# A change to a kernel

A Trainium2 kernel in raw Bass. Each change is traced through the code before it is run; then its result is given, and at the end why.

## The inputs

From the reference program:

~~~python
kernel_name = 'mk_xattn_ffn_d2_seqx_r4_f1dec4'
~~~

The reference program's inputs, by name, type and shape:

~~~text
x: float32 [4, 512, 512]
ctx_1024: float32 [4, 512, 256]
L0_xattn_Wq: float32 [128, 256]
L0_xattn_bq: float32 [128]
L0_xattn_Wk: float32 [128, 256]
L0_xattn_bk: float32 [128]
L0_ffn_gate_cp: float32 [8134]
L0_ffn_up_cp: float32 [8134]
L0_ffn_down_cp: float32 [8134]
L1_xattn_in_proj_w: float32 [512, 256]
L1_xattn_conv_w: float32 [512, 1, 4]
L1_xattn_conv_b: float32 [512]
L1_xattn_x_proj_w: float32 [48, 512]
L1_xattn_dt_proj_w: float32 [512, 16]
L1_xattn_dt_proj_b: float32 [512]
L1_xattn_A_log: float32 [512, 16]
L1_xattn_D: float32 [512]
L1_ffn_gate_kernel: float32 [512, 32]
L1_ffn_gate_proj: float32 [32, 512, 192]
L1_ffn_up_proj: float32 [32, 512, 192]
L1_ffn_down_proj: float32 [32, 192, 512]
~~~

## The kernel

This version passes the check below. Parts that the changes do not touch are left out, as marked.

~~~python
from contextlib import ExitStack
import numpy as np
import concourse.bass as bass
from concourse import mybir
ds = bass.ds
F32 = mybir.dt.float32
F32R = mybir.dt.float32r
U8, I32, U32 = mybir.dt.uint8, mybir.dt.int32, mybir.dt.uint32
ALU = mybir.AluOpType
ACT = mybir.ActivationFunctionType
AX = mybir.AxisListType.X
P = 128
NB, L, D = 4, 512, 512
DC = 256
KC = D // P
LT = L // P
NT = NB * LT
DK = 128
DI, NS, R, TAPS = 512, 16, 16, 4
INTER = 2048
NE, M, TOPK = 32, 192, 8
EPS = 1e-5
NCTRL = max(16, int(INTER * D / 128.9))
GW = 2 * P
NG = INTER // GW
IPAD = INTER + L
ROW = D + NE + 1
REGION = NB * L + P
# ... lines 29 to 35 stand in the diff
    i = np.clip(np.floor(t).astype(np.int64), 0, NCTRL - 2)
    t0, ia = t[::P], i[::P]
    ib = np.minimum(ia + 1, NCTRL - 2)
    r = (NCTRL - 1.0) / (n - 1)
    cubic = 0.5 * np.array([[0, -1, 2, -1], [2, 0, -5, 3], [0, 1, 4, -3], [0, 0, -1, 1]], np.float64)
    table = np.zeros((KC, 2, 4, 4, IPAD))
    taps = np.full((KC, 2, 4, IPAD), -1, np.int64)
    for ab, ix in enumerate((ia, ib)):
        f = (t0 - ix).reshape(INTER, KC).T
        for j in range(4):
            c0, c1, c2, c3 = cubic[j]
            shifted = [c0 + c1 * f + c2 * f**2 + c3 * f**3, c1 + 2 * c2 * f + 3 * c3 * f**2, c2 + 3 * c3 * f,
                       c3 + 0 * f]
            for p in range(4):
                table[:, ab, j, p, :INTER] = shifted[p]
# ... lines 51 to 59 left out
    by_down = second.reshape(P, D, NG, 2).transpose(2, 0, 3, 1).reshape(NG, P, 2 * D)
    masks = np.zeros((NG + 2, P, KC * GW + 2 * D), np.uint8)
    masks[:NG] = np.concatenate([by_gate, by_down], 2)
    return (table.reshape(P, IPAD).astype(np.float32), taps, powers.reshape(P, KC * 2 * P).astype(np.float32), masks)
def build(nc, a):
    ctx = ExitStack()
    def dram(name, shape):
        return nc.dram_tensor(name, shape, F32).ap()
    dt_d, dtu_d, du_d, y_d = (dram(n, (NB, KC, P, L)) for n in ("dt_d", "dtu_d", "du_d", "y_d"))
    bc_d = dram("bc_d", (NB, 2 * NS, L))
    rows_d = dram("rows_d", (NE * REGION + P, ROW))
    with ctx:
        X = ctx.enter_context(nc.sbuf_tensor("X", [P, NT, D], F32))
        ident = ctx.enter_context(nc.sbuf_tensor("ident", [P, P], F32))
        negA = ctx.enter_context(nc.sbuf_tensor("negA", [P, KC, NS], F32))
        bank = [ctx.enter_context(nc.psum_tensor(f"bank{i}", [P, 512], F32)) for i in range(8)]
        block_a(nc, a, X, ident, negA, bank, dt_d, dtu_d, du_d, bc_d)
        with ExitStack() as s:
            hT = s.enter_context(nc.sbuf_tensor("hT", [P, KC, NB * L], F32))
            Rt = [s.enter_context(nc.sbuf_tensor(f"R{n}", [P, IPAD], F32)) for n in ("gate", "up", "down")]
# ... lines 80 to 86 stand in the diff
    def sb(name, shape, dt=F32):
        return s.enter_context(nc.sbuf_tensor(f"{block_name}_{name}", shape, dt))
    def sem(name):
        return s.enter_context(nc.semaphore(f"{block_name}_{name}"))
    return sb, sem
def block_a(nc, a, X, ident, negA, bank, dt_d, dtu_d, du_d, bc_d):
    with ExitStack() as s:
        sb, sem = mem(nc, s, "A")
        ctxT = sb("ctxT", [P, 2, L])
        wqT, wkT = sb("wqT", [P, 2, DK]), sb("wkT", [P, 2, DK])
        bq, bk = sb("bq", [P, 1]), sb("bk", [P, 1])
        inwT = sb("inwT", [P, 2, DI])
        convw, convb = sb("convw", [P, KC, TAPS]), sb("convb", [P, KC])
        xpT = sb("xpT", [P, KC, R + 2 * NS])
        dpT, dpb, Dp = sb("dpT", [R, DI]), sb("dpb", [P, KC]), sb("Dp", [P, KC])
        alog = sb("alog", [P, KC, NS])
        st, mv, rstd = sb("st", [P, 4, 6]), sb("mv", [P, 4, 2]), sb("rstd", [P, 4])
        xn, XT = sb("xn", [P, LT, D]), sb("XT", [P, KC, L])
# ... lines 105 to 111 left out
        ld_x, ld_w, ld_ctx = sem("ld_x"), sem("ld_w"), sem("ld_ctx")
        qk_ps, qk_sb = sem("qk_ps"), sem("qk_sb")
        in_ps, conv_seed, conv_step, conv_done, u_done = (sem(n) for n in ("in_ps", "conv_seed", "conv_step", "conv_done", "u_done"))
        passed = sem("passed")
        ln_var, ln_root = sem("ln_var"), sem("ln_root")
        ln_step, xn_done, xT_ps, xT_sb = sem("ln_step"), sem("xn_done"), sem("xT_ps"), sem("xT_sb")
        e_ps, row_max, att_exp, att_inv, att_done = (sem(n) for n in ("e_ps", "row_max", "att_exp", "att_inv", "att_done"))
        aT_ps, aT_sb, o_ps, x1_done = sem("aT_ps"), sem("aT_sb"), sem("o_ps"), sem("x1_done")
        xd_ps, xd_sb, dt_ps, dt_abs, dt_pos = (sem(n) for n in ("xd_ps", "xd_sb", "dt_ps", "dt_abs", "dt_pos"))
        sp_exp, sp_one, sp_ln, sp_fix, sp_sum, dt_done = (sem(n) for n in ("sp_exp", "sp_one", "sp_ln", "sp_fix", "sp_sum", "dt_done"))
        dtu_done, du_done, stored, negA_exp, negA_done = (sem(n) for n in ("dtu_done", "du_done", "stored", "negA_exp", "negA_done"))
        block = s.enter_context(nc.Block())
        NW = 13
        @block.sync
        def _(sp):
            for dst, name in ((ident[:, :], "ident"), (wqT[:, :, :], "wqT"), (wkT[:, :, :], "wkT"), (bq[:, :], "bq"),
# ... lines 128 to 130 left out
                sp.dma_start(dst, a[name]).then_inc(ld_w, 16)
            for b in range(NB):
                sp.dma_start(X[:, b * LT:(b + 1) * LT, :], a["x"][b].rearrange("(t p) n -> p t n", p=P)).then_inc(ld_x, 16)
            with sp.Fori(0, NB) as b:
                sp.wait_ge(in_ps, b * 4)
                sp.dma_start(ctxT[:, :, :], a["ctxT"][ds(b, 1)].rearrange("o p c l -> p (o c) l")).then_inc(ld_ctx, 16)
                for wait, dst, src in ((xd_sb, bc_d[ds(b, 1)].rearrange("o n l -> (o n) l"), xdbl[R:R + 2 * NS, :]),
                                       (dt_done, dt_d[ds(b, 1)].rearrange("o k p l -> p (o k) l"), dtv[:, :, :]),
                                       (du_done, du_d[ds(b, 1)].rearrange("o k p l -> p (o k) l"), du[:, :, :]),
                                       (dtu_done, dtu_d[ds(b, 1)].rearrange("o k p l -> p (o k) l"), dtu[:, :, :])):
                    sp.wait_ge(wait, b + 1)
                    sp.dma_start(dst, src).then_inc(stored, 16)
            sp.wait_ge(stored, NB * 64)
        @block.tensor
        def _(pe):
            pe.wait_ge(ld_w, 16 * NW)
            with pe.Fori(0, NB) as b:
                pe.wait_ge(ld_ctx, b * 16 + 16)
                for n, w in enumerate((wqT, wkT)):
                    for c in range(2):
                        mm = pe.matmul(bank[n][:, :], w[:, c, :], ctxT[:, c, :], start=c == 0, stop=c == 1)
                    mm.then_inc(qk_ps, 1)
                for e in range(KC):
                    for c in range(2):
                        mm = pe.matmul(bank[2 + e][:, :], inwT[:, c, e * P:(e + 1) * P], ctxT[:, c, :], start=c == 0, stop=c == 1)
                    mm.then_inc(in_ps, 1)
                pe.wait_ge(xn_done, b * 4 + 4)
                for k in range(KC):
                    if k == 2:
                        pe.wait_ge(qk_sb, b * 2 + 2)
                    for t in range(LT):
                        mm = pe.transpose(bank[(6 + k) % 8][:, t * P:(t + 1) * P], xn[:, t, k * P:(k + 1) * P], ident[:, :])
                    mm.then_inc(xT_ps, 1)
# ... lines 164 to 167 left out
                pe.wait_ge(xT_sb, b * 4 + 4)
                for k in range(KC):
                    mm = pe.matmul(bank[6][0:R + 2 * NS, :], xpT[:, k, :], u[:, k, :], start=k == 0, stop=k == KC - 1)
                mm.then_inc(xd_ps, 1)
# ... lines 172 to 175 left out
                for k in range(KC):
                    for m in range(4):
                        mm = pe.transpose(bank[2 + k][:, m * P:(m + 1) * P], att[:, m, k * P:(k + 1) * P], ident[:, :])
                    mm.then_inc(aT_ps, 1)
# ... lines 180 to 182 left out
                for t in range(LT):
                    for k in range(KC):
                        mm = pe.matmul(bank[(7, 0, 1, 6)[t]][:, :], XT[:, k, t * P:(t + 1) * P], attT[:, k, :], start=k == 0, stop=k == KC - 1)
                    mm.then_inc(o_ps, 1)
                pe.wait_ge(x1_done, b * 4 + 4)
        @block.scalar
        def _(act):
            act.wait_ge(ld_w, 16 * NW)
            act.activation(alog[:, :, :], alog[:, :, :], ACT.Exp).then_inc(negA_exp, 1)
            with act.Fori(0, NB) as b:
# ... lines 193 to 201 left out
                for k in range(2):
                    act.wait_ge(xT_ps, b * 4 + k + 1)
                    act.activation(XT[:, k, :], bank[6 + k][:, :], ACT.Copy).then_inc(xT_sb, 1)
# ... lines 205 to 209 left out
                for k in range(2, 4):
                    act.wait_ge(xT_ps, b * 4 + k + 1)
                    act.activation(XT[:, k, :], bank[k - 2][:, :], ACT.Copy).then_inc(xT_sb, 1)
# ... lines 213 to 229 left out
        def _(v):
            v.wait_ge(negA_exp, 1)
            v.tensor_scalar(negA[:, :, :], alog[:, :, :], -1.0, None, ALU.mult).then_inc(negA_done, 1)
            v.wait_ge(ld_x, 16 * NB)
            with v.Fori(0, NB) as b:
                for t in range(LT):
                    i = v.bn_stats(st[:, t, :], X[:, ds(b * LT + t, 1), :])
                i.then_inc(ln_step, 1)
                v.wait_ge(ln_step, b * 3 + 1)
                v.sem_inc(passed)
# ... lines 240 to 243 left out
                v.tensor_scalar(rstd[:, :], mv[:, :, 1], EPS, None, ALU.add).then_inc(ln_var, 1)
# ... lines 245 to 247 left out
                for t in range(LT):
                    v.tensor_scalar(xn[:, t, :], X[:, ds(b * LT + t, 1), :].rearrange("p o n -> p (o n)"), mv[:, t, 0:1], rstd[:, t:t + 1],
                                    ALU.subtract, ALU.mult).then_inc(xn_done, 1)
                for e in range(KC):
                    v.wait_ge(conv_seed, b * 4 + e + 1)
                    for j in range(1, TAPS):
                        i = v.scalar_tensor_tensor(out=conv[:, e, j:], in0=bank[2 + e][:, 0:L - j],
                                                   scalar=convw[:, e, TAPS - 1 - j:TAPS - j], in1=conv[:, e, j:],
                                                   op0=ALU.mult, op1=ALU.add)
# ... lines 257 to 266 left out
                for k in range(KC):
                    i = v.tensor_scalar(du[:, k, :], u[:, k, :], Dp[:, k:k + 1], None, ALU.mult)
# ... lines 269 to 272 left out
                for m in range(4):
                    v.tensor_scalar(att[:, m, :], att[:, m, :], rinv[:, m:m + 1], None, ALU.mult).then_inc(att_done, 1)
                for k in range(KC):
                    v.wait_ge(dt_abs, b * 4 + k + 1)
                    v.tensor_scalar(pos[:, k, :], bank[(7, 0, 1, 6)[k]][:, :], dpb[:, k:k + 1], 0.0, ALU.add, ALU.max).then_inc(dt_pos, 1)
# ... lines 278 to 282 left out
                v.scalar_tensor_tensor(out=ex[:, :, :], in0=one[:, :, :], scalar=-1.0, in1=ex[:, :, :], op0=ALU.add, op1=ALU.subtract).then_inc(sp_fix, 1)
# ... lines 284 to 287 left out
                v.tensor_tensor(dtv[:, :, :], pos[:, :, :], ln[:, :, :], ALU.add).then_inc(dt_done, 1)
                for t in range(LT):
                    v.wait_ge(o_ps, b * 4 + t + 1)
                    v.tensor_tensor(X[:, ds(b * LT + t, 1), :].rearrange("p o n -> p (o n)"), bank[(7, 0, 1, 6)[t]][:, :],
                                    X[:, ds(b * LT + t, 1), :].rearrange("p o n -> p (o n)"), ALU.add).then_inc(x1_done, 1)
        @block.gpsimd
        def _(g):
            with g.Fori(0, NB) as b:
# ... lines 296 to 298 left out
                g.sem_inc(passed)
                g.tensor_scalar(one[:, :, :], ex[:, :, :], 1.0, None, ALU.add).then_inc(sp_one, 1)
# ... lines 301 to 303 left out
                g.tensor_tensor(dtu[:, :, :], dtv[:, :, :], u[:, :, :], ALU.mult).then_inc(dtu_done, 1)
def ln_statistics(v, X, st, mv, rstd, stats, root, n):
# ... lines 306 to 313 left out
    v.tensor_scalar(rstd[:, :], mv[:, :, 1], EPS, None, ALU.add).then_inc(stats, 1)
# ... lines 315 to 323 left out
def block_b0(nc, a, X, ident, bank, hT, Rt, powers):
    with ExitStack() as s:
        sb, sem = mem(nc, s, "B0")
        table = sb("table", [P, IPAD])
        st, mv, rstd, xn = sb("st", [P, NT, 6]), sb("mv", [P, NT, 2]), sb("rstd", [P, NT]), sb("xn", [P, 2, D])
        stats, root = sem("stats"), sem("root")
        ld, ln_step, xn_done, tr, hT_done, r_done = (sem(n) for n in ("ld", "ln_step", "xn_done", "tr", "hT_done", "r_done"))
# ... lines 331 to 339 left out
        def _(g):
            g.wait_ge(ld, 16 * 14)
            for n in range(3):
                g.tensor_tensor(Rt[n][:, :], Rt[n][:, :], table[:, :], ALU.mult).then_inc(r_done, 1)
# ... lines 344 to 352 left out
        def _(pe):
            with pe.Fori(0, NT // 2) as pair:
                for j in range(2):
                    pe.wait_ge(xn_done, pair * 2 + j + 1)
                    pe.wait_ge(hT_done, pair * 2)
                    for k in range(KC):
                        mm = pe.transpose(bank[j][:, k * P:(k + 1) * P], xn[:, j, k * P:(k + 1) * P], ident[:, :])
                    mm.then_inc(tr, 1)
        @block.scalar
        def _(act):
            ln_root(act, rstd, stats, root, 0)
            with act.Fori(0, NT // 2) as pair:
                for j in range(2):
                    act.wait_ge(tr, pair * 2 + j + 1)
                    act.activation(hT[:, :, ds((pair * 2 + j) * P, P)], bank[j][:, :].rearrange("p (k l) -> p k l", k=KC), ACT.Copy).then_inc(hT_done, 1)
def block_b(nc, a, X, negA, bank, hT, Rt, powers, dt_d, dtu_d, du_d, bc_d, y_d):
    with ExitStack() as s:
        sb, sem = mem(nc, s, "B")
# ... lines 371 to 383 left out
        ld_dt, ld_yac = sem("ld_dt"), sem("ld_yac")
        ld_bc, ld_msk = [sem(f"ld_bc{i}") for i in range(2)], [sem(f"ld_msk{i}") for i in range(2)]
        g_ps, u_ps, sil_done, inter_done, y_ps, add_done = (sem(n) for n in ("g_ps", "u_ps", "sil_done", "inter_done", "y_ps", "add_done"))
        passed = sem("passed")
        w_ps, w_first, w_done = sem("w_ps"), sem("w_first"), sem("w_done")
        dA_done, dBu_done, s_done, prod_done, yac_done, stored = (sem(n) for n in ("dA_done", "dBu_done", "s_done", "prod_done", "yac_done", "stored"))
# ... lines 390 to 399 left out
        UNITS = unit_order()
        COUNT = {k: n for n, k in enumerate(sorted(UNITS))}
        @block.sync
        def _(sp):
            sp.dma_start(words[0][:, :], a["masks"][0]).then_inc(ld_msk[0], 16)
            with sp.Fori(0, NB) as b:
                sp.wait_ge(s_done, b * IT)
                sp.dma_start(dtv[:, :, :], dt_d[ds(b, 1)].rearrange("o k p l -> p (o k) l")).then_inc(ld_dt, 16)
                sp.dma_start(dtu[:, :, :], dtu_d[ds(b, 1)].rearrange("o k p l -> p (o k) l")).then_inc(ld_dt, 16)
                for j in range(8):
# ... lines 410 to 413 left out
                    for m, t in ((0, Bb), (NS, Cb)):
                        src = bc_d[ds(b, 1), m + 2 * j:m + 2 * j + 2, :].rearrange("o n l -> o (n l)").broadcast_to([P, 2 * L])
                        sp.dma_start(t[j % 2][:, :, :].rearrange("p n l -> p (n l)"), src).then_inc(ld_bc[j % 2], 16)
                    if j == 0:
                        sp.wait_ge(stored, b * 16)
                        sp.dma_start(yac[:, :, :], du_d[ds(b, 1)].rearrange("o k p l -> p (o k) l")).then_inc(ld_yac, 16)
                        sp.wait_ge(w_done, b * 2 * NU + NU)
                        sp.dma_start(words[1][:, :], a["masks"][ds(b * 2 + 1, 1)].rearrange("o p n -> (o p) n")).then_inc(ld_msk[1], 16)
                    if j == 4:
                        sp.dma_start(words[0][:, :], a["masks"][ds(b * 2 + 2, 1)].rearrange("o p n -> (o p) n")).then_inc(ld_msk[0], 16)
                sp.wait_ge(yac_done, b * IT + IT)
                sp.dma_start(y_d[ds(b, 1)].rearrange("o k p l -> p (o k) l"), yac[:, :, :]).then_inc(stored, 16)
            sp.wait_ge(stored, NB * 16)
        def pe_unit(pe, unit, buf, b, done):
            pe.wait_ge(w_done, done)
            col = b * L + buf * GW if buf else b * L
            for ab, ps in enumerate((WA, WB)):
                if unit < 4:
                    for c in range(2):
                        cc = 2 * (unit % 2) + c
                        mm = pe.matmul(ps[:, c * GW:(c + 1) * GW], powers[:, cc, ab, :], Rt[unit // 2][:, ds(col, GW)], start=True, stop=True)
                else:
                    mm = pe.matmul(ps[:, :], powers[:, 2 * buf + unit - 4, ab, :], Rt[2][:, ds(b, D, 4)], start=True, stop=True)
            mm.then_inc(w_ps, 1)
        def act_unit(act, unit, buf, n):
            act.wait_ge(w_ps, n + 1)
            act.activation(w_unit(unit, buf), WA[:, :], ACT.Copy).then_inc(w_first, 1)
        def dve_unit(v, unit, buf, n, masks):
            v.wait_ge(ld_msk[buf], masks)
            v.wait_ge(w_first, n + 1)
            v.sem_inc(passed)
            m = msk[buf][:, (unit % 2) * 2 * GW:(unit % 2 + 1) * 2 * GW] if unit < 4 else msk[buf][:, 4 * GW + (unit - 4) * D:4 * GW + (unit - 3) * D]
            v.copy_predicated(w_unit(unit, buf), m, WB[:, :]).then_inc(w_done, 1)
        @block.tensor
        def _(pe):
            for unit in range(NU):
                pe_unit(pe, unit, 0, 0, unit)
            with pe.Fori(0, NB) as b:
                def w_slot(j, pos):
                    if (j, pos) in UNITS:
                        buf, unit = UNITS[(j, pos)]
                        n = NU + COUNT[(j, pos)]
                        pe_unit(pe, unit, buf, b if buf else b + 1, b * 2 * NU + n)
                def gate_up(j, ch):
                    q = 2 * j + ch
                    w, tb = j // 4, j % 4
                    pe.wait_ge(inter_done, b * 16 + max(q - 1, 0))
                    for ps, W, done in ((G[ch], Wg[w], g_ps), (U[ch], Wu[w], u_ps)):
                        for k in range(KC):
                            mm = pe.matmul(ps[:, :], W[:, k, ch * P:(ch + 1) * P], hT[:, k, tb * L:(tb + 1) * L], start=k == 0, stop=k == KC - 1)
                        mm.then_inc(done, 1)
                def down(j):
                    w = j // 4
                    pe.wait_ge(inter_done, b * 16 + 2 * j + 2)
                    for t in range(LT):
                        n = 4 * j + t
                        pe.wait_ge(add_done, b * 32 + max(n - 1, 0))
                        for ch in range(2):
                            mm = pe.matmul(Yb[t % 2][:, :], inter[j % 2][:, ch, t * P:(t + 1) * P], Wd[w][:, ch, :], start=ch == 0, stop=ch == 1)
                        mm.then_inc(y_ps, 1)
# ... lines 474 to 484 left out
        def _(act):
            for unit in range(NU):
                act_unit(act, unit, 0, unit)
            with act.Fori(0, NB) as b:
                def silu(j, ch):
                    q = 2 * j + ch
                    act.wait_ge(g_ps, b * 16 + q + 1)
                    act.wait_ge(inter_done, b * 16 + max(q - 1, 0))
                    act.activation(sil[ch][:, :], G[ch][:, :], ACT.Silu).then_inc(sil_done, 1)
# ... lines 494 to 498 left out
                for j in range(8):
                    for pos in range(2):
                        if (j, pos) in UNITS:
                            buf, unit = UNITS[(j, pos)]
# ... lines 503 to 507 left out
        def _(v):
            for unit in range(NU):
                dve_unit(v, unit, 0, unit, 16)
            with v.Fori(0, NB) as b:
                def mult(j, ch):
# ... lines 513 to 515 left out
                    if j >= 2:
                        v.wait_ge(y_ps, b * 32 + 4 * (j - 1))
                    else:
                        v.wait_ge(y_ps, b * 32)
                    v.tensor_tensor(inter[j % 2][:, ch, :], U[ch][:, :], sil[ch][:, :], ALU.mult).then_inc(inter_done, 1)
                def add(j, t):
                    v.wait_ge(y_ps, b * 32 + 4 * j + t + 1)
                    x = X[:, (j % 4) * LT + t, :]
                    v.tensor_tensor(x, Yb[t % 2][:, :], x, ALU.add).then_inc(add_done, 1)
                def drive(j, i):
# ... lines 526 to 529 left out
                    v.tensor_tensor(dBu[:, n % NR, :], dtu[:, i % 4, :], Bb[j % 2][:, i // 4, :], ALU.mult).then_inc(dBu_done, 1)
                def scan(n):
# ... lines 532 to 534 left out
                    v.tensor_tensor_scan(S[:, n % NR, :], dA[:, n % NR, :], dBu[:, n % NR, :], 0.0, ALU.mult, ALU.add).then_inc(s_done, 1)
                v.wait_ge(ld_dt, b * 32 + 32)
                for j in range(8):
                    for i in range(8):
# ... lines 539 to 547 left out
                        if i in (0, 4) and (j, i // 4) in UNITS:
                            buf, unit = UNITS[(j, i // 4)]
                            dve_unit(v, unit, buf, b * 2 * NU + NU + COUNT[(j, i // 4)], b * 16 + (16 if buf else 32))
                scan(IT - 1)
                mult(7, 1)
                for t in range(LT):
                    add(7, t)
        @block.gpsimd
        def _(g):
            with g.Fori(0, NB) as b:
                def weigh(n):
                    j, i = n // 8, n % 8
                    if i == 0:
                        g.wait_ge(ld_bc[j % 2], b * 128 + 32 * (j // 2 + 1))
                    g.wait_ge(s_done, b * IT + n + 1)
                    g.wait_ge(yac_done, b * IT + max(n - NQ + 1, 0))
                    g.tensor_tensor(prod[:, n % NQ, :], S[:, n % NR, :], Cb[j % 2][:, i // 4, :], ALU.mult).then_inc(prod_done, 1)
                def gather(n):
                    g.wait_ge(prod_done, b * IT + n + 1)
                    g.wait_ge(yac_done, b * IT + max(n - 3, 0))
                    g.tensor_tensor(yac[:, n % 4, :], yac[:, n % 4, :], prod[:, n % NQ, :], ALU.add).then_inc(yac_done, 1)
                for n in range(IT):
                    weigh(n)
# ... lines 571 to 575 left out
def block_c(nc, a, X, ident, bank, meta, y_d, rows_d):
    with ExitStack() as s:
        sb, sem = mem(nc, s, "C")
# ... lines 579 to 581 left out
        z, yg = sb("z", [P, LT, D]), sb("yg", [P, LT, L])
        gk, hT = sb("gk", [P, KC, NE]), sb("hT", [P, LT, D])
        row = [sb(f"row{i}", [P, LT, ROW]) for i in range(2)]
        tok = sb("tok", [P, NT], I32)
        before, ones = sb("before", [P, P]), sb("ones", [P, P])
# ... lines 587 to 589 left out
        where = [sb(f"where{i}", [P, LT, TOPK], I32) for i in range(2)]
        fill = sb("fill", [P, NE])
        pad = sb("pad", [P, ROW])
        incl, neg_base, tau, tau0 = sb("incl", [NE, NE]), sb("neg_base", [NE, 1]), sb("tau", [NE, NMETA]), sb("tau0", [1, NMETA])
        need_i, need_s, need, ends = sb("need_i", [NE, 1], I32), sb("need_s", [NE, 1], I32), sb("need", [NE, 1]), sb("ends", [NE, 1])
        past = sb("past", [NE, NMETA])
        ev, sc, dd, f0, f1 = (sb(n, [1, NMETA]) for n in ("ev", "sc", "dd", "f0", "f1"))
        i0, i1 = sb("i0", [1, NMETA], I32), sb("i1", [1, NMETA], I32)
        padrow = sb("padrow", [1, NE], I32)
        stats, root, ln_step, ln_var, ln_rooted = sem("stats"), sem("root"), sem("ln_step"), sem("ln_var"), sem("ln_rooted")
        ld_y, ld_c = [sem(f"ld_y{i}") for i in range(2)], sem("ld_c")
        z_in, z_done, g_done, yT_ps, x2_done, h_in, h_ps, h_sb, lg_ps = (sem(n) for n in ("z_in", "z_done", "g_done", "yT_ps", "x2_done", "h_in", "h_ps", "h_sb", "lg_ps"))
        passed = sem("passed")
        r_step, r_in, r_exp, chosen_done, rank_ps, where_done, scattered, fill_done = (
            sem(n) for n in ("r_step", "r_in", "r_exp", "chosen_done", "rank_ps", "where_done", "scattered", "fill_done"))
        fT_ps, need_done, ends_ps, past_done, meta_ps, m_step, padrow_done, stored = (
            sem(n) for n in ("fT_ps", "need_done", "ends_ps", "past_done", "meta_ps", "m_step", "padrow_done", "stored"))
        block = s.enter_context(nc.Block())
        RS = 15
        out = a["out"]
        consts = ((gk[:, :, :], "gk"), (tok[:, :], "tok"), (before[:, :], "before"), (ones[:, :], "ones"), (fill[:, :], "fill"),
                  (pad[:, 0:ROW - 1], "pad"), (pad[:, ROW - 1:ROW].bitcast(I32), "pad_tok"), (incl[:, :], "incl"),
                  (neg_base[:, :], "neg_base"), (tau[:, :], "tau"), (tau0[:, :], "tau0"))
        @block.sync
        def _(sp):
            for b in range(2):
                sp.dma_start(y[b][:, :, :], y_d[b].rearrange("k p l -> p k l")).then_inc(ld_y[b], 16)
            for dst, name in consts:
                sp.dma_start(dst, a[name]).then_inc(ld_c, 16)
            sp.wait_ge(ld_c, 16 * len(consts))
            sp.dma_start(rows_d[NE * REGION:NE * REGION + P, :], pad[:, :]).then_inc(stored, 16)
            sp.dma_start(out[NT * P:NT * P + P, :], pad[:, 0:D]).then_inc(stored, 16)
# ... lines 622 to 628 left out
            for e in range(NE):
                first = sp.value_load(padrow[0:1, e:e + 1], min_val=e * REGION, max_val=(e + 1) * REGION - P)
                sp.dma_start(rows_d[ds(first, P), :], pad[:, :]).then_inc(stored, 16)
            sp.wait_ge(stored, 16 * (2 + NB + NE))
        @block.gpsimd
        def _(g):
            with g.Fori(0, NB // 2) as pair:
                for h in range(2):
                    g.wait_ge(where_done, pair * 2 + h + 1)
                    g.sem_inc(passed)
                    for t in range(LT):
                        for k in range(TOPK):
                            g.indirect_dma_start(rows_d[:, :], bass.IndirectOffsetOnAxis(ap=where[h][:, t, k:k + 1].bitcast(U32), axis=0),
# ... lines 642 to 644 left out
        def _(v):
# ... lines 646 to 649 left out
            def batch(base, h):
                def step(i, n):
                    i.then_inc(r_step, 1)
                    v.wait_ge(r_step, base * RS + n)
                    if n in (4, 5, 13):
                        v.sem_inc(passed)
# ... lines 656 to 660 left out
                v.tensor_tensor(yg[:, :, :], y[h][:, :, :], z[:, :, :], ALU.mult).then_inc(g_done, 1)
                for t in range(LT):
                    v.wait_ge(yT_ps, base * 4 + t + 1)
                    x = X[:, ds(base * LT + t, 1), :].rearrange("p o n -> p (o n)")
                    v.tensor_tensor(x, bank[t][:, :], x, ALU.add).then_inc(x2_done, 1)
                v.wait_ge(x2_done, base * 4 + 4)
                v.sem_inc(passed)
                for t in range(LT):
                    i = v.bn_stats(st2[:, t, :], X[:, ds(base * LT + t, 1), :])
                i.then_inc(ln_step, 1)
                v.wait_ge(ln_step, base * 3 + 1)
                v.sem_inc(passed)
# ... lines 673 to 676 left out
                v.tensor_scalar(rstd2[:, :], mv2[:, :, 1], EPS, None, ALU.add).then_inc(ln_var, 1)
# ... lines 678 to 681 left out
                for t in range(LT):
                    v.tensor_scalar(row[h][:, t, 0:D], X[:, ds(base * LT + t, 1), :].rearrange("p o n -> p (o n)"), mv2[:, t, 0:1],
                                    rstd2[:, t:t + 1], ALU.subtract, ALU.mult).then_inc(h_in, 1)
                v.tensor_copy(row[h][:, :, ROW - 1:ROW].bitcast(I32), tok[:, ds(base * LT, LT)].rearrange("p (t o) -> p t o", o=1))
                v.wait_ge(lg_ps, base + 1)
                logits = bank[0][:, 0:LT * NE].rearrange("p (t e) -> p t e", t=LT)
                step(v.tensor_reduce(mx[:, :], logits, AX, ALU.max), 1)
                v.tensor_tensor(lg[:, :, :], logits, one(mx), ALU.subtract).then_inc(r_in, 1)
                v.wait_ge(r_exp, base + 1)
                step(v.tensor_reduce(sm[:, :], ex[:, :, :], AX, ALU.add), 2)
                step(v.reciprocal(inv[:, :], sm[:, :]), 3)
                step(v.tensor_tensor(pr[:, :, :], ex[:, :, :], one(inv), ALU.mult), 4)
                for t in range(LT):
                    i = v.max(top[:, t, :], pr[:, t, :])
                step(i, 5)
                for t in range(LT):
                    i = v.match_replace(rest[:, t, :], top[:, t, :], pr[:, t, :], -1.0)
                step(i, 6)
                step(v.tensor_scalar(chosen[:, :, :], rest[:, :, :], 0.0, None, ALU.is_lt), 7)
                v.sem_inc(chosen_done)
                step(v.tensor_tensor(rest[:, :, :], chosen[:, :, :], pr[:, :, :], ALU.mult), 8)
                step(v.tensor_reduce(tsum[:, :], rest[:, :, :], AX, ALU.add), 9)
                step(v.reciprocal(tinv[:, :], tsum[:, :]), 10)
                step(v.tensor_tensor(row[h][:, :, D:D + NE], rest[:, :, :], one(tinv), ALU.mult), 11)
                v.wait_ge(rank_ps, base + 1)
                ranks = bank[1][:, 0:LT * NE].rearrange("p (t e) -> p t e", t=LT)
                step(v.tensor_tensor(place[:, :, :], ranks, fill[:, :].rearrange("p (o e) -> p o e", o=1).broadcast_to([P, LT, NE]), ALU.add), 12)
                step(v.tensor_tensor(place[:, :, :], place[:, :, :], chosen[:, :, :], ALU.mult), 13)
                for t in range(LT):
                    i = v.max(top_place[:, t, :], place[:, t, :])
                step(i, 14)
                v.tensor_scalar(where[h][:, :, :], top_place[:, :, :], -1.0, None, ALU.add).then_inc(where_done, 1)
                step(v.tensor_tensor(fill[:, :], bank[2][:, 0:NE], fill[:, :], ALU.add), 15)
                v.sem_inc(fill_done)
# ... lines 716 to 718 left out
            v.tensor_scalar(padrow[:, :], fill[0:1, :], -1.0, None, ALU.add).then_inc(padrow_done, 1)
            v.wait_ge(fT_ps, 1)
            n = [0]
            def step(i):
                n[0] += 1
                i.then_inc(m_step, 1)
                v.wait_ge(m_step, n[0])
            step(v.tensor_scalar(need_i[:, :], bank[3][0:NE, 0:1], neg_base[:, 0:1], P - 1.0, ALU.add, ALU.add))
            step(v.tensor_scalar(need_s[:, :], need_i[:, :], 7, None, ALU.logical_shift_right))
            v.tensor_scalar(need[:, :], need_s[:, :], 1.0, None, ALU.max).then_inc(need_done, 1)
            v.wait_ge(ends_ps, 1)
            step(v.tensor_copy(ends[:, :], bank[4][0:NE, 0:1]))
            v.tensor_scalar(past[:, :], tau[:, :], ends[:, 0:1], None, ALU.is_ge).then_inc(past_done, 1)
            v.wait_ge(meta_ps, 1)
            step(v.tensor_copy(ev[:, :], bank[5][0:1, 0:NMETA]))
            step(v.tensor_copy(sc[:, :], bank[6][0:1, 0:NMETA]))
            step(v.tensor_tensor(dd[:, :], tau0[:, :], sc[:, :], ALU.subtract))
            step(v.tensor_scalar(f0[:, :], dd[:, :], float(P), None, ALU.mult))
            step(v.scalar_tensor_tensor(out=f1[:, :], in0=ev[:, :], scalar=float(REGION), in1=f0[:, :], op0=ALU.mult, op1=ALU.add))
            step(v.tensor_scalar(meta[:, BASE, :], f1[:, :], float(NE * REGION), None, ALU.min))
            step(v.tensor_scalar(f0[:, :], ev[:, :], float(NE - 1 - AHEAD), None, ALU.is_le))
            step(v.scalar_tensor_tensor(out=meta[:, NEW, :], in0=dd[:, :], scalar=0.0, in1=f0[:, :], op0=ALU.is_equal, op1=ALU.mult))
            step(v.tensor_scalar(meta[:, SRC, :], ev[:, :], float(AHEAD), float(NE - 1), ALU.add, ALU.min))
            step(v.tensor_scalar(i0[:, :], ev[:, :], float(AHEAD), None, ALU.add))
            step(v.tensor_scalar(meta[:, DST, :], i0[:, :], NW4 - 1, None, ALU.bitwise_and))
# ... lines 744 to 749 stand in the diff
            with act.Fori(0, NB) as b:
                act.wait_ge(z_in, b + 1)
                act.activation(z[:, :, :], z[:, :, :], ACT.Silu).then_inc(z_done, 1)
                act.wait_ge(ln_var, b + 1)
                act.activation(rstd2[:, :], rstd2[:, :], ACT.Sqrt).then_inc(ln_rooted, 1)
                for t in range(LT):
                    act.wait_ge(h_ps, b * 4 + t + 1)
                    act.activation(hT[:, t, :], bank[4 + t][:, :], ACT.Copy).then_inc(h_sb, 1)
                act.wait_ge(r_in, b + 1)
                act.activation(ex[:, :, :], lg[:, :, :], ACT.Exp).then_inc(r_exp, 1)
        @block.tensor
        def _(pe):
            pe.wait_ge(ld_c, 16 * len(consts))
            with pe.Fori(0, NB // 2) as pair:
                for h in range(2):
                    b = pair * 2 + h
                    pe.wait_ge(g_done, b + 1)
                    for t in range(LT):
                        for k in range(KC):
                            mm = pe.transpose(bank[t][:, k * P:(k + 1) * P], yg[:, k, t * P:(t + 1) * P], ident[:, :])
                        mm.then_inc(yT_ps, 1)
                    for t in range(LT):
                        pe.wait_ge(h_in, b * 4 + t + 1)
                        for k in range(KC):
                            mm = pe.transpose(bank[4 + t][:, k * P:(k + 1) * P], row[h][:, t, k * P:(k + 1) * P], ident[:, :])
                        mm.then_inc(h_ps, 1)
                    for t in range(LT):
                        pe.wait_ge(h_sb, b * 4 + t + 1)
                        for k in range(KC):
                            mm = pe.matmul(bank[0][:, t * NE:(t + 1) * NE], hT[:, t, k * P:(k + 1) * P], gk[:, k, :], start=k == 0, stop=k == KC - 1)
                    mm.then_inc(lg_ps, 1)
# ... lines 781 to 785 left out
                    for t in range(LT):
                        mm = pe.matmul(bank[2][:, 0:NE], ones[:, :], chosen[:, t, :], start=t == 0, stop=t == LT - 1)
                    mm.then_inc(rank_ps, 1)
                    pe.wait_ge(fill_done, b + 1)
            pe.transpose(bank[3][0:NE, 0:P], fill[:, :], ident[:, :]).then_inc(fT_ps, 1)
            pe.wait_ge(need_done, 1)
            pe.matmul(bank[4][0:NE, 0:1], incl[:, :], need[:, :], start=True, stop=True).then_inc(ends_ps, 1)
            pe.wait_ge(past_done, 1)
            pe.matmul(bank[5][0:1, 0:NMETA], ones[0:NE, 0:1], past[:, :], start=True, stop=True)
            pe.matmul(bank[6][0:1, 0:NMETA], need[:, :], past[:, :], start=True, stop=True).then_inc(meta_ps, 1)
def block_d(nc, a, ident, bank, meta, rows_d):
    with ExitStack() as s:
        sb, sem = mem(nc, s, "D")
        GUW, MH = 2 * M, M // 2
        wgu, wd = sb("wgu", [P, NW4, KC * GUW]), sb("wd", [MH, NW4, 2 * D])
        rows = [sb(f"rows{i}", [P, ROW]) for i in range(4)]
        xT = [sb(f"xT{i}", [P, KC * P]) for i in range(2)]
        sil, inner = [sb(f"sil{i}", [P, M]) for i in range(2)], [sb(f"inner{i}", [P, M]) for i in range(2)]
# ... lines 804 to 810 stand in the diff
        block = s.enter_context(nc.Block())
        def field(eng, f, tile, hi):
            return eng.value_load(meta[0:1, f, ds(tile, 1)], min_val=0, max_val=hi)
        @block.sync
        def _(sp):
            def load_rows(tile, i):
                first = field(sp, BASE, tile, NE * REGION)
                sp.dma_start(rows[i][:, :], rows_d[ds(first, P), :]).then_inc(ld_rows[i], 16)
            for e in range(AHEAD):
                sp.dma_start(wgu[:, e, :], a["wgu"][e]).then_inc(ld_w0, 16)
# ... lines 821 to 838 stand in the diff
                pe.wait_ge(ld_rows[i], (n - i) // 4 * 16 + 16 if isinstance(n, int) else n)
                for k in range(KC):
                    mm = pe.transpose(pT[:, k * P:(k + 1) * P], rows[i][:, k * P:(k + 1) * P], ident[:, :])
                mm.then_inc(xT_ps, 1)
            def gate_up(buf, i):
                for k in range(KC):
                    mm = pe.matmul(pgu[i % 2][:, 0:GUW], xT[i % 2][:, k * P:(k + 1) * P],
                                   wgu[:, ds(buf, 1), k * GUW:(k + 1) * GUW].rearrange("p o n -> p (o n)"), start=k == 0, stop=k == KC - 1)
                mm.then_inc(gu_ps, 1)
            turn_rows(0, 0)
            buf = field(pe, CUR, 0, NW4 - 1)
            pe.wait_ge(ld_w0, 32 * AHEAD)
            pe.wait_ge(xT_sb, 1)
# ... lines 852 to 880 stand in the diff
                act.wait_ge(xT_ps, n + 1)
                act.activation(xT[i % 2][:, :], pT[:, :], ACT.Copy).then_inc(xT_sb, 1)
            def silu(n, i):
                act.wait_ge(gu_ps, n + 1)
                act.activation(sil[i % 2][:, :], pgu[i % 2][:, 0:M], ACT.Silu).then_inc(sil_done, 1)
            turn(0, 0)
# ... lines 887 to 895 stand in the diff
                col = field(v, COL, tile, NE - 1)
                v.wait_ge(sil_done, tile + 1)
                v.scalar_tensor_tensor(out=inner[i % 2][:, :], in0=sil[i % 2][:, :], scalar=rows[i % 4][:, ds(col + D, 1)],
# ... lines 899 to 920 stand in the diff
    x = {k: np.ascontiguousarray(v) for k, v in inputs.items()}
    table, taps, powers, masks = spline_constants()
    def chunked(w):
        return w.reshape(-1, P, w.shape[-1]).transpose(1, 0, 2)
    def windows(cp):
        return np.where(taps >= 0, cp[np.maximum(taps, 0)], np.float32(0)).reshape(KC * 2 * 4, IPAD)
    gu = np.concatenate([x["L1_ffn_gate_proj"], x["L1_ffn_up_proj"]], 2)
    gu = gu.reshape(NE, KC, P, 2 * M).transpose(0, 2, 1, 3).reshape(NE, P, KC * 2 * M)
    down = x["L1_ffn_down_proj"].reshape(NE, 2, M // 2, D).transpose(0, 2, 1, 3).reshape(NE, M // 2, 2 * D)
    tiles = np.arange(NMETA, dtype=np.float32)
    region = np.arange(NE, dtype=np.float32) * REGION + 1
    arrays = {
        "x": x["x"],
        "ctxT": x["ctx_1024"].transpose(0, 2, 1).reshape(NB, 2, P, L).transpose(0, 2, 1, 3),
# ... lines 935 to 945 left out
        "wgu": gu, "wd": down,
# ... lines 947 to 949 left out
        "pad": np.zeros((P, ROW - 1), np.float32), "pad_tok": NB * L + np.arange(P, dtype=np.int32)[:, None],
        "tau": np.tile(tiles, (NE, 1)), "tau0": tiles[None],
        "ident": np.eye(P, dtype=np.float32), "table": table, "powers": powers.reshape(P, KC, 2, P), "masks": masks.view(np.int32),
# ... lines 953 to 958 left out
    a["out"] = nc.dram_tensor("out_x", (NB * L + P, D), F32, kind="ExternalOutput").ap()
    build(nc, a)
    return run(nc, [sent], core_ids=[0]).results[0]["out_x"][:NB * L].reshape(NB, L, D)
~~~

## The check

Each version is built for the chip and then run in the instruction-level simulator with its race detector on. The run must end, and the outputs must be finite and agree with the reference within bounds. A version can fail by a data race, a semaphore race, a deadlock, NaN or inf, wrong values, a read of memory that it has not written, or a refusal by the build. The simulator fills memory that was never written with NaN and refuses most reads of bytes that still belong to an earlier tile.

## Change 1, to the kernel above

~~~diff
--- before.py
+++ after.py
@@ -29,7 +29,7 @@
 NTILE = -(-(NB * L * TOPK // P + NE - 1) // 4) * 4
 NMETA = NTILE + 4
 NW4, AHEAD = 4, 3
-BASE, NEW, SRC, DST, CUR, COL = range(6)
+BASE, NEW, SRC, DST, CUR, COL, WLD, GO, RLD = range(9)
 def spline_constants():
     n = INTER * D
     t = np.linspace(0.0, NCTRL - 1.0, n, dtype=np.float64)
@@ -80,7 +80,7 @@
             powers = s.enter_context(nc.sbuf_tensor("powers", [P, KC, 2, P], F32))
             block_b0(nc, a, X, ident, bank, hT, Rt, powers)
             block_b(nc, a, X, negA, bank, hT, Rt, powers, dt_d, dtu_d, du_d, bc_d, y_d)
-        meta = ctx.enter_context(nc.sbuf_tensor("meta", [1, 6, NMETA], I32))
+        meta = ctx.enter_context(nc.sbuf_tensor("meta", [1, 9, NMETA], I32))
         block_c(nc, a, X, ident, bank, meta, y_d, rows_d)
         block_d(nc, a, ident, bank, meta, rows_d)
 def mem(nc, s, block_name):
@@ -744,6 +744,12 @@
             step(v.tensor_copy(i1[:, :], ev[:, :]))
             step(v.tensor_scalar(meta[:, CUR, :], i1[:, :], NW4 - 1, None, ALU.bitwise_and))
             step(v.tensor_scalar(meta[:, COL, :], ev[:, :], float(NE - 1), None, ALU.min))
+            step(v.tensor_scalar(f0[:, :], ev[:, :], float(NE - 1), 1.0, ALU.min, ALU.add))
+            step(v.tensor_scalar(meta[:, WLD, :], f0[:, :], 32.0, None, ALU.mult))
+            step(v.tensor_scalar(i0[:, :], sc[:, :], 3.0, None, ALU.add))
+            step(v.tensor_scalar(i1[:, :], i0[:, :], 2, 4, ALU.logical_shift_right, ALU.logical_shift_left))
+            step(v.tensor_scalar(meta[:, RLD, :], i1[:, :], 16.0, None, ALU.add))
+            step(v.tensor_scalar(meta[:, GO, :], ev[:, :], float(NE), None, ALU.is_lt))
         @block.scalar
         def _(act):
             ln_root(act, rstd, stats, root, 0)
@@ -804,7 +810,7 @@
         iT = [sb(f"iT{i}", [MH, 2 * P]) for i in range(2)]
         ysb = [sb(f"y{i}", [P, D]) for i in range(4)]
         pT, piT, pgu, py = bank[0], bank[1], [bank[2], bank[3]], [bank[4], bank[5]]
-        ld_rows, ld_w, ld_w0 = [sem(f"ld_rows{i}") for i in range(4)], [sem(f"ld_w{i}") for i in range(4)], sem("ld_first_w")
+        ld_rows, ld_w, ld_w0 = [sem(f"ld_rows{i}") for i in range(4)], sem("ld_w"), sem("ld_first_w")
         passed = sem("passed")
         xT_ps, xT_sb, gu_ps, sil_done, inner_done, iT_ps, iT_sb, y_ps, y_sb, added = (
             sem(n) for n in ("xT_ps", "xT_sb", "gu_ps", "sil_done", "inner_done", "iT_ps", "iT_sb", "y_ps", "y_sb", "added"))
@@ -821,18 +827,24 @@
                 sp.dma_start(wd[:, e, :], a["wd"][e]).then_inc(ld_w0, 16)
             for i in range(4):
                 load_rows(i, i)
+            sp.wait_ge(ld_w0, 32 * AHEAD)
+            sp.sem_inc(ld_w, 32 * AHEAD)
             with sp.Fori(0, NTILE // 4) as q:
-                for i in range(4):
-                    new = field(sp, NEW, q * 4 + i, 1)
-                    src, dst = field(sp, SRC, q * 4 + i, NE - 1), field(sp, DST, q * 4 + i, NW4 - 1)
-                    for W, name in ((wgu, "wgu"), (wd, "wd")):
-                        sp.dma_start(W[:, ds(dst, 1), :].rearrange("p o n -> p (o n)"), a[name][ds(src, 1)].rearrange("o p n -> p (o n)"),
-                                     cond=new > 0).then_inc(ld_w[i], 16)
-                    sp.wait_ge(added, 16 * (q * 4 + i) + 16)
-                    load_rows(q * 4 + i + 4, i)
+                with sp.If(field(sp, GO, q * 4, 1) > 0):
+                    for i in range(4):
+                        with sp.If(field(sp, NEW, q * 4 + i, 1) > 0):
+                            src, dst = field(sp, SRC, q * 4 + i, NE - 1), field(sp, DST, q * 4 + i, NW4 - 1)
+                            sp.wait_ge(ld_w, src * 32)
+                            for W, name in ((wgu, "wgu"), (wd, "wd")):
+                                sp.dma_start(W[:, ds(dst, 1), :].rearrange("p o n -> p (o n)"),
+                                             a[name][ds(src, 1)].rearrange("o p n -> p (o n)")).then_inc(ld_w, 16)
+                        first = field(sp, BASE, q * 4 + i + 4, NE * REGION)
+                        sp.wait_ge(added, 16 * (q * 4 + i) + 16)
+                        sp.dma_start(rows[i][:, :], rows_d[ds(first, P), :]).then_inc(ld_rows[i], 16)
+            all_rows = field(sp, RLD, NMETA - 1, 16 * (NTILE // 4 + 1))
+            sp.wait_ge(ld_w, 32 * NE)
             for i in range(4):
-                sp.wait_ge(ld_rows[i], 16 * (NTILE // 4 + 1))
-                sp.wait_ge(ld_w[i], 32 * (NTILE // 4))
+                sp.wait_ge(ld_rows[i], all_rows)
         @block.tensor
         def _(pe):
             def turn_rows(n, i):
@@ -852,29 +864,28 @@
             gate_up(buf, 0)
             turn_rows(1, 1)
             with pe.Fori(0, NTILE // 4) as q:
-                for i in range(4):
-                    t = q * 4 + i
-                    buf, next_buf = field(pe, CUR, t, NW4 - 1), field(pe, CUR, t + 1, NW4 - 1)
-                    pe.wait_ge(inner_done, t + 1)
-                    for c in range(2):
-                        mm = pe.transpose(piT[0:MH, c * P:(c + 1) * P], inner[i % 2][:, c * MH:(c + 1) * MH], ident[:, :])
-                    mm.then_inc(iT_ps, 1)
-                    pe.wait_ge(xT_sb, t + 2)
-                    if i >= AHEAD - 1:
-                        pe.wait_ge(ld_w[i + 1 - AHEAD], q * 32 + 32)
-                    else:
-                        pe.wait_ge(ld_w[i + 5 - AHEAD], q * 32)
-                    gate_up(next_buf, i + 1)
-                    j = (i + 2) % 4
-                    pe.wait_ge(ld_rows[j], (q * 16 + 16) if i + 2 < 4 else (q * 16 + 32))
-                    for k in range(KC):
-                        mm = pe.transpose(pT[:, k * P:(k + 1) * P], rows[j][:, k * P:(k + 1) * P], ident[:, :])
-                    mm.then_inc(xT_ps, 1)
-                    pe.wait_ge(iT_sb, t + 1)
-                    for c in range(2):
-                        mm = pe.matmul(py[i % 2][:, :], iT[i % 2][:, c * P:(c + 1) * P],
-                                       wd[:, ds(buf, 1), c * D:(c + 1) * D].rearrange("p o n -> p (o n)"), start=c == 0, stop=c == 1)
-                    mm.then_inc(y_ps, 1)
+                with pe.If(field(pe, GO, q * 4, 1) > 0):
+                    for i in range(4):
+                        t = q * 4 + i
+                        buf, next_buf = field(pe, CUR, t, NW4 - 1), field(pe, CUR, t + 1, NW4 - 1)
+                        next_load = field(pe, WLD, t + 1, 32 * NE)
+                        pe.wait_ge(inner_done, t + 1)
+                        for c in range(2):
+                            mm = pe.transpose(piT[0:MH, c * P:(c + 1) * P], inner[i % 2][:, c * MH:(c + 1) * MH], ident[:, :])
+                        mm.then_inc(iT_ps, 1)
+                        pe.wait_ge(xT_sb, t + 2)
+                        pe.wait_ge(ld_w, next_load)
+                        gate_up(next_buf, i + 1)
+                        j = (i + 2) % 4
+                        pe.wait_ge(ld_rows[j], (q * 16 + 16) if i + 2 < 4 else (q * 16 + 32))
+                        for k in range(KC):
+                            mm = pe.transpose(pT[:, k * P:(k + 1) * P], rows[j][:, k * P:(k + 1) * P], ident[:, :])
+                        mm.then_inc(xT_ps, 1)
+                        pe.wait_ge(iT_sb, t + 1)
+                        for c in range(2):
+                            mm = pe.matmul(py[i % 2][:, :], iT[i % 2][:, c * P:(c + 1) * P],
+                                           wd[:, ds(buf, 1), c * D:(c + 1) * D].rearrange("p o n -> p (o n)"), start=c == 0, stop=c == 1)
+                        mm.then_inc(y_ps, 1)
         @block.scalar
         def _(act):
             def turn(n, i):
@@ -887,9 +898,10 @@
             silu(0, 0)
             turn(1, 1)
             with act.Fori(0, NTILE // 4) as q:
-                for i in range(4):
-                    silu(q * 4 + i + 1, i + 1)
-                    turn(q * 4 + i + 2, i + 2)
+                with act.If(field(act, GO, q * 4, 1) > 0):
+                    for i in range(4):
+                        silu(q * 4 + i + 1, i + 1)
+                        turn(q * 4 + i + 2, i + 2)
         @block.vector
         def _(v):
             def weigh(tile, i):
@@ -899,22 +911,24 @@
                                        in1=pgu[i % 2][:, M:2 * M], op0=ALU.mult, op1=ALU.mult).then_inc(inner_done, 1)
             weigh(0, 0)
             with v.Fori(0, NTILE // 4) as q:
-                for i in range(4):
-                    t = q * 4 + i
-                    v.wait_ge(iT_ps, t + 1)
-                    v.tensor_copy(iT[i % 2][:, :], piT[0:MH, 0:2 * P]).then_inc(iT_sb, 1)
-                    weigh(t + 1, i + 1)
-                    v.wait_ge(y_ps, t + 1)
-                    v.tensor_copy(ysb[i][:, :], py[i % 2][:, :]).then_inc(y_sb, 1)
+                with v.If(field(v, GO, q * 4, 1) > 0):
+                    for i in range(4):
+                        t = q * 4 + i
+                        v.wait_ge(iT_ps, t + 1)
+                        v.tensor_copy(iT[i % 2][:, :], piT[0:MH, 0:2 * P]).then_inc(iT_sb, 1)
+                        weigh(t + 1, i + 1)
+                        v.wait_ge(y_ps, t + 1)
+                        v.tensor_copy(ysb[i][:, :], py[i % 2][:, :]).then_inc(y_sb, 1)
         @block.gpsimd
         def _(g):
             with g.Fori(0, NTILE // 4) as q:
-                for i in range(4):
-                    g.wait_ge(y_sb, q * 4 + i + 1)
-                    g.sem_inc(passed)
-                    g.indirect_dma_start(a["out"], bass.IndirectOffsetOnAxis(ap=rows[i][:, ROW - 1:ROW].bitcast(U32), axis=0),
-                                         ysb[i][:, :], None, compute_op=ALU.add).then_inc(added, 16)
-                    g.wait_ge(added, 16 * (q * 4 + i) + 16)
+                with g.If(field(g, GO, q * 4, 1) > 0):
+                    for i in range(4):
+                        g.wait_ge(y_sb, q * 4 + i + 1)
+                        g.sem_inc(passed)
+                        g.indirect_dma_start(a["out"], bass.IndirectOffsetOnAxis(ap=rows[i][:, ROW - 1:ROW].bitcast(U32), axis=0),
+                                             ysb[i][:, :], None, compute_op=ALU.add).then_inc(added, 16)
+                        g.wait_ge(added, 16 * (q * 4 + i) + 16)
 def kernel(**inputs):
     import concourse.bacc as bacc
     from concourse.bass_utils import run_bass_kernel_spmd as run
~~~

### Trace

1. The hunks in order.
 - Field names: WLD=6, GO=7, RLD=8 are added.
 - `meta` grows from [1,6,NMETA] to [1,9,NMETA].
 - Block C, Vector: six more `step` instructions on `f0`, `i0`, `i1` and three new `meta` rows.
 - Block D: the four `ld_w{i}` semaphores become one `ld_w`.
 - Sync: a wait on `ld_w0`, then `sem_inc(ld_w, 96)`. The loop body sits under `If(GO)`, the weight loads under `If(NEW)`, and the final waits change.
 - Tensor: the body is under `If(GO)`, and it waits for `ld_w` at a loaded value.
 - Scalar, Vector, GpSimd: the same bodies under `If(GO)`.

2. Sizes. NB\*L\*TOPK/P = 2048\*8/128 = 128, plus 31 is 159, rounded to 4: NTILE = 160, NMETA = 164. `meta` goes from 3936 to 5904 bytes per partition, a growth of 1968 bytes. In block D the large items are X 32768, `wgu` 4\*4\*384\*4 = 24576 and `wd` 4\*1024\*4 = 16384, far from the roughly 208 KiB usable per the Trainium skill's SBUF page. Space closes.

3. New meta rows, by value. `ev` is the count of experts with `ends` <= tile; `sc` is the sum of their needs. Let S be the total of needs, each at least 1 by `ALU.max` with 1.0; S is at most 159.
 - WLD: `f0 = min(ev,31)+1`, times 32. Tile 0 gives 32. An expert 5 tile gives 192. A tile past S gives 32\*32 = 1024, equal to `32 * NE`, the bound in `field`.
 - RLD at column 163: all experts are past, `sc = S`, `i0 = S+3`, `i1 = ((S+3)>>2)<<4` = 16\*ceil(S/4), plus 16. For S = 159: 162>>2 = 40, 640, 656. The bound is 16\*(40+1) = 656. For S = 141: 144>>2 = 36, 576, 592.
 - GO: 1 where `ev < 32`, else 0; bound 1.
 All values are small integers, exact in fp32.

4. Are the operands legal and ordered? The two-shift instruction reads int32 `i0` and writes int32 `i1`, both operations being bit-vector ones; the single shift on `need_i` has the same operand kinds, and the shift amounts 2 and 4 lie below the 32 where saturation starts. `i0` is converted from fp32 by an arithmetic add, not by the shift. `f0` was last read by the NEW step and `i1` by the CUR step. Every `step` increments `m_step` and waits for its own count, so the overwrites and each read after write are held. The Vector page warns that same-engine read-after-write needs this wait; `v.wait_ge(m_step, n[0])` supplies it, also after GO. Block D starts after block C's block.

5. Do all engines agree on the number of groups? Each tests GO at `q*4`, true exactly when q\*4 < S. `ev` does not fall with tile, so once false it stays false. With G = ceil(S/4), groups 0..G-1 run on all five. Trip 0: PE waits `inner_done` 1, from `weigh(0,0)`, then `xT_sb` 2 from `turn(1,1)`. At the last group, tile t = 4G-1: Tensor makes `gu_ps` for tile 4G and `xT_ps` for 4G+1; Scalar's `silu(t+1)` and `turn(t+2)` consume exactly these; Vector's `weigh(t+1)` needs `sil_done` t+2, which exists. No engine waits for group G. The skipped tiles are at or past S and hold pad rows, so no token is lost.

6. Row loads. Four in the prologue and one per slot per group: `ld_rows[i]` ends at 16\*(G+1), which is `all_rows`. In the last group with q = G-1, slots j=0 and j=1 are needed at `q*16+32` = 16(G+1), met by Sync's loads under the same group once `added` for tiles 4q and 4q+1 arrives. Is there a cycle? PE at i=2 needs row slot 0, which needs `added` of tile 4q; that tile's output was issued by PE at i=0. No cycle. BASE is read at most at column 163, in range, and is clipped to the pad region for tiles past S.

7. Could the single `ld_w` be met by the wrong load? The Trainium skill's DMA page warns that two DMAs in flight on one semaphore can fill each other's count. `sp.sem_inc(ld_w, 32 * AHEAD)` makes 96 after `wait_ge(ld_w0, 96)`. At tile 0, `src` = 3: `wait_ge(ld_w, 96)`, then two DMAs, reaching 128. For `src` = 4 the wait is 128, so both loads of expert 3 have landed before either load of 4 starts. For `src` = 31 the wait is 992, the end 1024. Only the two DMAs of one expert overlap, and every wait value is a multiple of 32, the complete count of a pair. PE's wait for expert e is 32(e+1), and load e+1 is issued only after that value. The count is unambiguous.

8. Are all `src` values issued in order and once? NEW is `dd == 0` times `ev <= 28`; each expert has at least one tile, so exactly one tile per expert has `dd` = 0. Experts 0..28 give `src` 3..31: 29 loads\*32 + 96 = 1024, equal to the final `32 * NE`. The first tile of expert 28 is below S, in a group that runs. That final wait closes.

9. Slot reuse. Load `src = ev+3` goes into slot (ev+3)&3, the slot of expert ev-1. It is issued at tile t, expert ev's first, after Sync has waited for `added` of t-1. That stands behind GpSimd's `y_sb` wait, Vector's copy after `y_ps`, and PE's down matmul of t-1, later in PE order than gate_up of t-1. Both `wgu` and `wd` readers are finished. For ev=0 the slot is 3, unused.

10. Trailing tile 4G: `next_buf` = 32&3 = 0 where `ev` = 32, holding expert 28. WLD there is 1024, so every load has landed, and nothing is still writing slot 0. All loads were issued without dependence on this wait: expert 28's first tile lies at least three tiles before S-1. Suppose S-1 = t: loads for 31 were issued at expert 28's first tile, gated only by earlier `added` values and DMA completions. No deadlock. COL is clipped to 31.

11. Does PE see the weights of experts 0 to 2? Its prologue `pe.wait_ge(ld_w0, 32 * AHEAD)` already orders those reads; the `ld_w` waits of 32, 64 and 96 are met by Sync's increment alone, as no DMA on `ld_w` starts before 96.

12. The increment of 96 on a semaphore that DMAs later use. The DMA page's table says to dedicate one semaphore, "must be 0 at first DMA use". Here it holds 96. By the counting rule on the same page each engine adds 1 and the issuer adds the remainder, so the rise is relative: 96 to 112 to 128. The arithmetic does not break, and the first DMA follows the wait for 96, so increment and wait are ordered. Whether a builder or simulator check refuses a nonzero or mixed semaphore is not shown by the printed lines; this remains a risk.

13. Registers and reads: GpSimd newly reads `meta` through `value_load`, which is SBUF, not PSUM. Register-valued waits `src * 32` and `next_load` sit in the branches that load them. `all_rows` is loaded after the loop, outside any branch.

14. Forecast: no data fault, lost count or cycle follows from the traced lines. The riskiest new access is the weight read in `gate_up(next_buf, i + 1)`, closed by `pe.wait_ge(ld_w, next_load)` together with `sp.wait_ge(ld_w, src * 32)`, which keeps one expert in flight. The remaining doubt is the seeded DMA semaphore of step 12. The version is expected to pass.

Verdict before the run: it passes the check (chance of passing: 80 in 100).

### Result

The version passed the check.

## Why change 1 passed

A near version failed with a semaphore race:

~~~text
SemaphoreRace: The program ends on core 0 but no engine of the core is ordered after these semaphore increments. Wait for each on core 0 before the program ends (a plain Pool drain also waits for Pool's own DMAs):
  semaphore $208 D_ld_rows2: SP (I-5042) (incremented it to 592)
  semaphore $209 D_ld_rows3: SP (I-5143) (incremented it to 592)
~~~

From that version to this one:

~~~diff
--- before.py
+++ after.py
@@ -30,5 +30,5 @@
 NMETA = NTILE + 4
 NW4, AHEAD = 4, 3
-BASE, NEW, SRC, DST, CUR, COL, WLD, GO = range(8)
+BASE, NEW, SRC, DST, CUR, COL, WLD, GO, RLD = range(9)
 def spline_constants():
     n = INTER * D
@@ -81,5 +81,5 @@
             block_b0(nc, a, X, ident, bank, hT, Rt, powers)
             block_b(nc, a, X, negA, bank, hT, Rt, powers, dt_d, dtu_d, du_d, bc_d, y_d)
-        meta = ctx.enter_context(nc.sbuf_tensor("meta", [1, 8, NMETA], I32))
+        meta = ctx.enter_context(nc.sbuf_tensor("meta", [1, 9, NMETA], I32))
         block_c(nc, a, X, ident, bank, meta, y_d, rows_d)
         block_d(nc, a, ident, bank, meta, rows_d)
@@ -747,4 +747,7 @@
             step(v.tensor_scalar(f0[:, :], ev[:, :], float(NE - 1), 1.0, ALU.min, ALU.add))
             step(v.tensor_scalar(meta[:, WLD, :], f0[:, :], 32.0, None, ALU.mult))
+            step(v.tensor_scalar(i0[:, :], sc[:, :], 3.0, None, ALU.add))
+            step(v.tensor_scalar(i1[:, :], i0[:, :], 2, 4, ALU.logical_shift_right, ALU.logical_shift_left))
+            step(v.tensor_scalar(meta[:, RLD, :], i1[:, :], 16.0, None, ALU.add))
             step(v.tensor_scalar(meta[:, GO, :], ev[:, :], float(NE), None, ALU.is_lt))
         @block.scalar
@@ -839,7 +842,8 @@
                         sp.wait_ge(added, 16 * (q * 4 + i) + 16)
                         sp.dma_start(rows[i][:, :], rows_d[ds(first, P), :]).then_inc(ld_rows[i], 16)
+            all_rows = field(sp, RLD, NMETA - 1, 16 * (NTILE // 4 + 1))
             sp.wait_ge(ld_w, 32 * NE)
             for i in range(4):
-                sp.wait_ge(ld_rows[i], 16)
+                sp.wait_ge(ld_rows[i], all_rows)
         @block.tensor
         def _(pe):
~~~

The easiest place to break was the end of Sync's program. Under `If(GO)` the number of row loads depends on the data, so the old constant wait of 16*(160//4+1) = 656 would never be met when fewer groups run. A wait that is too low leaves the last loads unordered.

The near version waited only with `sp.wait_ge(ld_rows[i], 16)`. Its message says that no engine is ordered after the increments of `D_ld_rows2` and `D_ld_rows3` to 592. Since 592 = 16*(36+1), 36 groups ran. In the last one, q = 35, Tensor waits `q * 16 + 32` = 592 for slots 0 and 1, but only `q * 16 + 16` = 576 for slots 2 and 3. That is why only those two are named.

This version computes RLD = 16*ceil(S/4) + 16 from `sc`, S being the total of needed tiles. For S of 141 to 144 that is 592. `sp.wait_ge(ld_rows[i], all_rows)` then covers all four slots exactly. The deciding rule, that some engine of the core must be ordered after each DMA increment before the program ends, comes from the message. Before the change, the constant 656 did this job because all 40 trips always ran.

The trace in hindsight. The forecast was right. Step 3 (RLD is 592 for S = 141) and step 6 (`ld_rows[i]` ends at `16*(G+1)`, "which is `all_rows`") decided it. Step 6 checked slots 0 and 1 inside the loop, but never said that slots 2 and 3 are ordered only by the final wait. The trace named the weight read as the riskiest place, not this one. Step 12's doubt is settled for the build and simulator: they accept `ld_w` at 96 before its first DMA, although the DMA page says the semaphore must be 0 then. That on the chip is not run. Step 4's two-shift instruction, judged partly by likeness to the `need_i` shift, also built and gave the right values.

To carry over. When a fixed trip count becomes data-dependent, recount each DMA semaphore's final value and check that some engine waits for exactly that value before the program ends, especially for slots whose last load has no consumer.
